# A change to a kernel

A Trainium2 kernel in raw Bass. Each change is traced through the code before it is run; then its result is given, and at the end why.

## The inputs

The reference program's inputs, by name, type and shape:

~~~text
L0_attn_x: float32 [2, 2048, 512]
L0_attn_q_w: float32 [512, 512]
L0_attn_k_w: float32 [32, 512]
L0_attn_v_w: float32 [32, 512]
L0_attn_o_w: float32 [512, 512]
L0_ffn_router_logits: float32 [512, 8]
L0_ffn_gating_einsum: float32 [8, 2, 512, 512]
L0_ffn_linear: float32 [8, 512, 512]
L0_ffn_per_expert_scale: float32 [8]
L0_ffn_router_scale: float32 [512]
L1_attn_W_in: float32 [512, 1536]
L1_attn_b_in: float32 [1536]
L1_attn_W_out: float32 [512, 512]
L1_attn_b_out: float32 [512]
L1_attn_gamma: float32 [512]
L1_attn_beta: float32 [512]
L1_ffn_gate_w: float32 [1408, 512]
L1_ffn_up_w: float32 [1408, 512]
L1_ffn_down_w: float32 [512, 1408]
L1_ffn_gate_s: float32 [1408]
L1_ffn_up_s: float32 [1408]
L1_ffn_down_s: float32 [512]
~~~

## The kernel

This version passes the check below. Parts that the changes do not touch are left out, as marked.

~~~python
from contextlib import ExitStack
import concourse.bass as bass
from concourse import mybir
F32 = mybir.dt.float32
F32R = mybir.dt.float32r
I32 = mybir.dt.int32
U32 = mybir.dt.uint32
ALU = mybir.AluOpType
ACT = mybir.ActivationFunctionType
AX = mybir.AxisListType
P = 128
B, S, D = 2, 2048, 512
T = B * S
NT = T // P
DC = D // P
E, H = 8, 512
TOPK = 2
SLOT_TILES = T * TOPK // P + E
USED_TILES = SLOT_TILES - 1
SLOTS = USED_TILES * P
# ... lines 21 to 23 left out
IC = INTER // P
# ... lines 25 to 27 left out
WPIECES = 6
WPIECE = 2 * H
class Memory:
# ... lines 31 to 34 left out
    def sb(self, name, shape, dt=F32):
        return self.ctx.enter_context(self.nc.sbuf_tensor(f"{self.stage}_{name}", shape, dt))
# ... lines 37 to 46 left out
    def sems(self, name, n):
        return [self.sem(f"{name}{k}") for k in range(n)]
def looped(eng, n, unroll, step, head=False):
    rounds = n // unroll
    for k in range(unroll if head else 0):
        step(k, k, 0, False)
    with eng.Fori(1 if head else 0, rounds - 1) as i:
        for k in range(unroll):
            step(i * unroll + k, k, i, False)
    for k in range(unroll):
        step((rounds - 1) * unroll + k, k, rounds - 1, True)
def spread(ap, n, axis=2):
    wide = ap.unsqueeze(axis)
# ... lines 60 to 62 left out
def warm(pe, const, to, n):
    for _ in range(n):
        pe.matmul(to, const["ident"][:], const["ones"][:], start=True, stop=True, skip_group_check=True)
def setup_stage(nc, const):
    with ExitStack() as ctx:
        mem = Memory(nc, ctx, "setup")
# ... lines 69 to 71 left out
        def _(pool):
            pool.memset(const["ident"][:], 0.0).then_inc(filled, 1)
# ... lines 74 to 77 left out
            pool.affine_select(out=const["ident"][:], in_=const["ident"][:], compare_op=ALU.not_equal, fill=1.0,
                               base=0, pattern=[[-1, P]], channel_multiplier=1).then_inc(picked, 1)
            pool.affine_select(out=const["before"][:], in_=const["before"][:], compare_op=ALU.is_gt, fill=0.0,
                               base=0, pattern=[[1, P]], channel_multiplier=-1).then_inc(picked, 1)
            pool.wait_ge(picked, 2)
# ... lines 83 to 90 stand in the diff
        mv = mem.sb("mv", [P, 2, 2])
        var = mem.sb("var", [P, NT])
        sd = mem.sb("sd", [P, NT])
        rstd = mem.sb("rstd", [P, NT])
        wl = mem.sb("wl", [P, DC, E])
        rs = mem.sb("rs", [P, DC])
        wr = mem.sb("wr", [P, DC, E])
        esc = mem.sb("esc", [P, E])
        small = {n: mem.sb(n, [P, NT]) for n in
                 ("ms", "msd", "rr", "top1", "top2", "at1", "at2", "gap", "egap", "den")}
# ... lines 101 to 106 stand in the diff
                "oh": block_of(4, TOPK), "part": block_of(4 + TOPK, TOPK)}
        both = lgT[:, (4 + 2 * TOPK) * W:(5 + 2 * TOPK) * W, :].rearrange("p w (e t) -> p (w e) t", t=NT)
        wide["lg"] = mem.sb("lg", [P, NT, E])
        iota_e = mem.sb("iota_e", [P, E])
        iota_e8 = mem.sb("iota_e8", [P, E])
# ... lines 112 to 114 left out
        tiles = mem.sb("tiles", [P, E])
        lower = mem.sb("lower", [P, E, E])
        end = mem.sb("end", [P, E])
        base = mem.sb("base", [P, E])
# ... lines 119 to 122 left out
        token, slotf, tilef, rowf = (mem.sb(n, [P, TOPK * NT]) for n in ("token", "slotf", "tilef", "rowf"))
        in_tile, in_row = mem.sb("in_tile", [P, TOPK * NT, SLOT_TILES], F32R), mem.sb("in_row", [P, TOPK * NT, P], F32R)
        tr = mem.ps("tr", [P, 2, D])
        lg_ps = mem.ps("lg", [P, NT, E])
        pre_ps = mem.ps("pre", [P, E, NT])
        tot_ps = mem.ps("tot", [P, E, NT])
        rows_ps = mem.ps("rows", [P, SLOT_TILES])
# ... lines 130 to 136 stand in the diff
        bn_rdy, mv_rdy, sd_rdy, rstd_rdy, y_rdy, tr_rdy, yT_rdy, lgT_rdy, lgT_kept, lg_rdy = (
            mem.sem(n) for n in ("bn_rdy", "mv_rdy", "sd_rdy", "rstd_rdy", "y_rdy", "tr_rdy", "yT_rdy", "lgT_rdy", "lgT_kept", "lg_rdy"))
        step_done, msd_rdy, gap_rdy, egap_rdy, both_rdy, summed, totals_rdy, ranked, tile_rdy, token_rdy, row_rdy, rows_rdy, tab_rdy, turned = (
# ... lines 140 to 170 stand in the diff
        def _(pool):
            pool.iota(iota_e[:], [[1, E]], base=0, channel_multiplier=0, allow_small_or_imprecise_dtypes=True).then_inc(iotas, 1)
# ... lines 173 to 179 stand in the diff
                pool.memset(flip[:, e:e + 1], 0.0 if e == E - 1 else (-1.0) ** e).then_inc(iotas, 1)
                pool.memset(upto[:, e:e + 1], 0.0 if e == E - 1 else 1.0).then_inc(iotas, 1)
                pool.memset(follow[:, e:e + 1], e + 2.0 if e + 2 < E else 0.0).then_inc(iotas, 1)
            pool.memset(within[:], 1.0).then_inc(ones_set, 1)
            pool.memset(inside[:], 1.0).then_inc(ones_set, 1)
            pool.memset(below[:], float(P)).then_inc(ones_set, 1)
            pool.wait_ge(ones_set, 3)
            pool.affine_select(out=within[:], in_=within[:], compare_op=ALU.is_gt, fill=0.0, base=0,
                               pattern=[[NT, EH], [1, NT]], channel_multiplier=-1).then_inc(picked, 1)
            pool.affine_select(out=inside[:], in_=inside[:], compare_op=ALU.is_gt, fill=0.0, base=NT,
                               pattern=[[NT, EH]], channel_multiplier=-1).then_inc(picked, 1)
            pool.affine_select(out=below[:], in_=below[:], compare_op=ALU.is_gt, fill=0.0, base=0,
                               pattern=[[1, E], [-1, E]], channel_multiplier=0).then_inc(picked, 1)
            pool.wait_ge(picked, 2)
            pool.affine_select(out=within[:], in_=within[:], compare_op=ALU.is_ge, fill=0.0, base=0,
                               pattern=[[-NT, EH], [0, NT]], channel_multiplier=1).then_inc(picked, 1)
            pool.affine_select(out=inside[:], in_=inside[:], compare_op=ALU.is_ge, fill=0.0, base=0,
                               pattern=[[-NT, EH]], channel_multiplier=1).then_inc(picked, 1)
            for n in range(WPIECES):
                pool.wait_ge(neg_rdy, n + 1)
                pool.dma_start(piece(box["lo"], n).bitcast(F32), box["raw"][:, n % 2, :], accum_op=ALU.add).then_inc(wlo_in[n % 2], 16)
            for k in range(2):
                pool.wait_ge(wlo_in[k], 16 * (WPIECES // 2))
        @block.scalar
        def _(act):
            def deviation(t, k):
                act.wait_ge(mv_rdy, t + 1)
                act.activation(sd[:, bass.ds(t, 1)], mv[:, k % 2, 1:2], ACT.Sqrt, bias=const["eps"][:]).then_inc(sd_rdy, 1)
            def step(t, k, i, last):
                if not (last and k == NX - 1):
                    deviation(t + 1, k + 1)
# ... lines 211 to 224 stand in the diff
            act.activation(small["egap"][:], small["gap"][:], ACT.Exp).then_inc(egap_rdy, 1)
            for n in range(WPIECES):
                act.wait_ge(raw_in[n], 16)
                act.activation(piece(box["hi"], n), piece(box["lo"], n).bitcast(F32), ACT.Copy).then_inc(whi_rdy, 1)
# ... lines 229 to 231 left out
                act.activation(box["raw"][:, n % 2, :], piece(box["hi"], n).bitcast(F32), ACT.Copy, scale=-1.0).then_inc(neg_rdy, 1)
        @block.tensor
        def _(pe):
            def turn(t, k):
                pe.wait_ge(y_rdy, t + 1)
                pe.wait_ge(yT_rdy, t + 3)
                for c in range(DC):
                    ins = pe.transpose(tr[:, k % 2, c * P:(c + 1) * P], yb[:, k % NX, c * P:(c + 1) * P], const["ident"][:])
                ins.then_inc(tr_rdy, 1)
            def step(t, k, i, last):
                pe.wait_ge(yT_rdy, t + 5)
                pe.wait_ge(lgT_kept, t + 1)
                for c in range(DC):
                    ins = pe.matmul(lgT_ps[k % 2], wr[:, c, :], yT[:, k % 2, c * P:(c + 1) * P],
                                    start=(c == 0), stop=(c == DC - 1), skip_group_check=True)
                ins.then_inc(lgT_rdy, 1)
                if not (last and k >= NX - 2):
                    turn(t + 2, k + 2)
            if not given:
                pe.sem_inc(yT_rdy, 4)
                pe.sem_inc(lgT_kept, 2)
                pe.wait_ge(wr_rdy, DC)
                turn(0, 0)
# ... lines 255 to 263 stand in the diff
                ins = pe.matmul(tot_cols[:, h:h + 1], both[:, es, :], const["ones"][:, 0:1], start=True, stop=True)
            ins.then_inc(summed, 1)
            pe.matmul(pre_ps[:], const["before"][:], both, start=True, stop=True)
            pe.wait_ge(picked, 5)
            pe.wait_ge(totals_rdy, 1)
# ... lines 269 to 273 left out
            for c in range(5):
                ins = pe.matmul(tab_ps[:, c, :], tabf[0:SLOT_TILES, c:c + 1], const["ident"][0:SLOT_TILES, 0:SLOT_TILES], start=True, stop=True, skip_group_check=True)
            ins.then_inc(turned, 1)
            for q in range(TOPK * NT):
# ... lines 278 to 280 left out
                ins = pe.matmul(rows_ps[:], in_row[:, q, :], in_tile[:, q, :], start=(q == 0), stop=(q == TOPK * NT - 1))
            ins.then_inc(rows_rdy, 1)
        @block.vector
        def _(dve):
            steps = [0]
            def then(ins):
                steps[0] += 1
                ins.then_inc(step_done, 1)
                dve.wait_ge(step_done, steps[0])
            def router():
                dve.wait_ge(w_in, 48)
# ... lines 292 to 298 stand in the diff
            def keep_variance(t, k):
                dve.wait_ge(mv_rdy, t + 1)
                dve.tensor_copy(var[:, bass.ds(t, 1)], mv[:, k % 2, 1:2])
            def step(t, k, i, last):
                ahead = not (last and k == NX - 1)
                kn = (k + 1) % NX
                if ahead:
                    stats(t + 1, kn, i + (1 if kn == 0 else 0))
                    dve.wait_ge(bn_rdy, t + 2)
                dve.wait_ge(sd_rdy, t + 1)
                dve.reciprocal(rstd[:, bass.ds(t, 1)], sd[:, bass.ds(t, 1)]).then_inc(rstd_rdy, 1)
# ... lines 310 to 316 stand in the diff
                if ahead:
                    keep_variance(t + 1, kn)
            if given:
                dve.wait_ge(iotas, 2)
                lg = given
            else:
# ... lines 323 to 325 left out
                moments(0, 0)
                keep_variance(0, 0)
                looped(dve, NT, NX, step)
                then(dve.tensor_tensor(small["ms"][:], rstd[:], rstd[:], ALU.mult))
                then(dve.tensor_tensor(small["ms"][:], small["ms"][:], var[:], ALU.mult))
# ... lines 331 to 337 stand in the diff
            oh = [wide["oh"][:, k * NT:(k + 1) * NT, :] for k in range(TOPK)]
            def best(values, top, at, onehot):
                then(dve.tensor_reduce(top[:], values[:], AX.X, ALU.max))
                then(dve.tensor_tensor(wide["eq"][:], values[:], spread(top[:], E), ALU.is_equal))
                then(dve.scalar_tensor_tensor(wide["cand"][:], wide["eq"][:], -float(E), spread(iota_e8[:], NT, 1), ALU.mult, ALU.add))
                then(dve.tensor_reduce(at[:], wide["cand"][:], AX.X, ALU.min))
                then(dve.tensor_tensor(onehot[:], spread(at[:], E), spread(iota_e[:], NT, 1), ALU.is_equal))
# ... lines 345 to 352 left out
            then(dve.tensor_tensor(wide["part"][:], wide["oh"][:], spread(esc[:], TOPK * NT, 1), ALU.mult))
# ... lines 354 to 359 left out
            then(dve.tensor_reduce(base[:], lower[:], AX.X, ALU.add))
            dve.scalar_tensor_tensor(end[:], base[:], 1.0 / P, tiles[:], ALU.mult, ALU.add).then_inc(step_done, 1)
            steps[0] += 1
            then(dve.tensor_tensor(wide["pos"][:], pre_ps[:].rearrange("p e t -> p t e"), spread(base[:], NT, 1), ALU.add))
            for k in range(TOPK):
# ... lines 365 to 373 left out
            def hot(n):
# ... lines 375 to 378 left out
                dve.tensor_tensor(in_tile[:, q, :], in_tile[:, q, :].bitcast(F32), spread(token[:, q], SLOT_TILES), ALU.mult).then_inc(token_rdy, 1)
            dve.wait_ge(iotas, 7 + 3 * E)
# ... lines 381 to 390 left out
            dve.tensor_scalar(tab[1], tab[1], float(WPIECES * WPIECE), None, ALU.mult).then_inc(tab_rdy, 1)
# ... lines 392 to 407 left out
def expert_stage(nc, stage, const, yn, ys, w_experts, box, plan, tested=None):
    with ExitStack() as ctx:
        mem = Memory(nc, ctx, stage)
        w_hi, w_lo, raw = box["hi"], box["lo"], box["raw"]
        AHEAD, NX = 8, 4
        xb = mem.sb("xb", [P, AHEAD * D])
# ... lines 414 to 423 left out
        at = mem.ps("at", [P, 2, H])
# ... lines 425 to 430 left out
        raw_in, w_rdy, hi_w = mem.sems("raw_in", 2), mem.sem("w_rdy"), mem.sem("hi_w")
        rows_rdy, x_in, st, hi_next = mem.sem("rows_rdy"), mem.sems("x_in", AHEAD), mem.sems("st", 2), mem.sem("hi_next")
# ... lines 433 to 439 left out
        def _(pool):
            def follower(j):
                return pool.value_load(plan["next"][0:1, 0, bass.ds(j, 1)], min_val=0, max_val=E - 1)
            def gather(j, m, before=None):
                pool.tensor_copy(rows[:, m:m + 1], plan["rows"][:, bass.ds(j, 1)]).then_inc(rows_rdy, 1)
# ... lines 445 to 448 left out
                ).then_inc(x_in[m], 16)
                return loaded
            def load(e, n):
                pool.dma_start(raw[:, n % 2, :], w_experts[bass.ds(e, 1), :, n, :].rearrange("a p m -> (a p) m")).then_inc(raw_in[n % 2], 16)
            def refill(j, e):
                with pool.If(e > 0):
# ... lines 455 to 458 left out
                    for n in range(WPIECES):
                        pool.wait_ge(raw_in[n % 2], read * (16 * WPIECES // 2) + 16 * (n // 2 + 1))
                        part = bass.ds(off + n * WPIECE, WPIECE)
                        pool.tensor_tensor(w_hi[:, part], raw[:, n % 2, :], const["ones"][:, 0:1].to_broadcast([P, WPIECE]), ALU.mult).then_inc(hi_w, 1)
                        pool.wait_ge(hi_w, read * WPIECES + (n + 1))
                        pool.tensor_tensor(w_lo[:, part], raw[:, n % 2, :], w_hi[:, part].bitcast(F32), ALU.subtract).then_inc(w_rdy, 1)
                        pool.wait_ge(w_rdy, e * WPIECES + (n + 1))
# ... lines 466 to 469 left out
            pool.sem_inc(w_rdy, WPIECES)
# ... lines 471 to 490 left out
            for s in range(2):
                pool.wait_ge(raw_in[s], 16 * ((E - 2) * WPIECES // 2 + 1))
        @block.sync
        def _(sp):
            sp.sem_inc(st[0], 16)
            sp.sem_inc(st[1], 16)
            def step(j, k, i, last):
                if tested and k == 0 and not last:
                    sp.wait_ge(ever_rdy, i + 1)
                    sp.dma_start(raw_c[:], ffn_w[:, bass.ds(i, 1), :].rearrange("p a d -> p (a d)")).then_inc(c_in, 16)
                    sp.dma_start(ffn_kept[:, bass.ds(i, 1), :], ffn_w[:, bass.ds(i, 1), :]).then_inc(c_kept, 16)
                sp.wait_ge(ob_rdy, j + 1)
                sp.dma_start(ys[bass.ds(j * P, P), :], ob[:, k, :]).then_inc(st[k], 16)
# ... lines 504 to 510 left out
        def _(pe):
            warm(pe, const, tr[:, 0, 0:P], 14)
            used = pe.value_load(plan["used"][0:1, 0:1], min_val=FULL, max_val=NTL)
            def where_used(j, matmuls, done):
                if isinstance(j, int) and j >= FULL:
                    with pe.If(used > j):
                        matmuls()
                    with pe.Else():
                        pe.sem_inc(done, 1)
                else:
                    matmuls()
            def turn_rows(j, m, i):
                k = m % 2
                pe.wait_ge(x_in[m], 16 * (i + 1))
# ... lines 525 to 528 left out
            def up(j, m):
                need = pe.value_load(plan["tile"][0:1, 0, bass.ds(j, 1)], min_val=1, max_val=E)
                off = pe.value_load(plan["tile"][0:1, 1, bass.ds(j, 1)], min_val=0, max_val=WPIECES * WPIECE)
                pe.wait_ge(w_rdy, need * WPIECES)
# ... lines 533 to 560 left out
            pe.sem_inc(xlo_rdy, 2)
            pe.sem_inc(alo_rdy, 2)
            pe.sem_inc(ac_rdy, 1)
            pe.sem_inc(dn_rdy, 2)
# ... lines 565 to 568 left out
            def pair(j, m, i):
# ... lines 570 to 592 left out
        def _(act):
            def x_part(j, m):
                act.wait_ge(tr_rdy, j + 1)
                act.activation(x_hi[:, m, :], tr[:, m % 2, :], ACT.Copy).then_inc(xhi_rdy, 1)
# ... lines 597 to 599 left out
            def a_part(j, k):
                act.wait_ge(at_rdy, j + 1)
                act.activation(a_hi[:, k, :], at[:, k, :], ACT.Copy).then_inc(ahi_rdy, 1)
            def out(j, k, i):
                act.wait_ge(dn_rdy, j + 3)
                act.wait_ge(st[k], 16 * (i + 1))
                act.activation(ob[:, k, :], dn[:, k, :], ACT.Copy).then_inc(ob_rdy, 1)
# ... lines 607 to 610 left out
            def pair(j, m, i):
# ... lines 612 to 619 left out
                if tested:
                    act.wait_ge(c_in, i * 16 + 16)
                    act.activation(hi_c[:], raw_c[:], ACT.Copy).then_inc(chi_rdy, 1)
# ... lines 623 to 637 left out
        def _(dve):
# ... lines 639 to 644 left out
            def a_part(j, k):
                dve.wait_ge(ahi_rdy, j + 1)
                dve.tensor_tensor(a_lo[:, k, :], at[:, k, :], a_hi[:, k, :].bitcast(F32), ALU.subtract).then_inc(alo_rdy, 1)
# ... lines 648 to 653 left out
            def pair(j, m, i):
# ... lines 655 to 667 left out
            with dve.Fori(0, PAIRS // 2 - 1) as r:
                for n in range(2):
                    pair(r * 4 + (2 * n + 2), 2 * n + 2, r * 2 + n)
            for n in range(2 * (PAIRS // 2 - 1), PAIRS):
                pair(2 * n + 2, 2 * n + 2, n)
# ... lines 673 to 685 left out
def projection_stage(nc, stage, const, x, x_new, joined, q_w, k_w, v_w, q_parts, kst, v, spare):
    with ExitStack() as ctx:
        mem = Memory(nc, ctx, stage)
# ... lines 689 to 691 left out
        NX, NGB, NY, NQB = 8, 6, 2, 4
        AHEAD = GA
        spare = spare.rearrange("p t a b -> p t (a b)")
        raw_q, raw_kv = spare[:, 0:DC, :], spare[:, DC, :].rearrange("p (c f) -> p c f", c=DC)
        xb = spare[:, DC + 1:DC + 1 + NX, :]
        gb = spare[:, DC + 1 + NX:DC + 1 + NX + TOPK * NGB, :].rearrange("p (n k) d -> p n k d", k=TOPK)
        yb = mem.sb("yb", [P, NY, D])
# ... lines 699 to 709 left out
        names = ("kv_in", "kvhi_rdy", "kvlo_rdy", "qwhi_rdy", "qwlo_rdy", "ones_rdy", "one_rdy", "x_rdy", "bn_rdy", "mv_rdy", "sd_rdy",
                 "rs_rdy", "shift_rdy", "y_rdy", "tr_rdy", "hi_rdy", "lo_rdy", "q_rdy", "qhi_rdy", "qlo_rdy", "kv_rdy", "khi_rdy", "klo_rdy",
                 "vT_rdy", "v_rdy", "v_kept")
        sm = {n: mem.sem(n) for n in names}
        w_in, x_in, g_in, x_st, q_st = (mem.sems(n, k) for n, k in (("w_in", DC), ("x_in", NX), ("g_in", NGB), ("x_st", NX), ("q_st", NQB)))
        block = ctx.enter_context(nc.Block())
        def tile_of(buf, t):
            return buf[:, t // GA % 2, :, t % GA * P:(t % GA + 1) * P]
# ... lines 718 to 724 stand in the diff
            def reload(t):
                sp.wait_ge(sm["y_rdy"], t + 1)
                sp.wait_ge(x_st[t % NX], 16 * (t // NX + 1))
                load(t + NX)
            def query(s):
# ... lines 730 to 738 left out
            for t in range(NX):
                load(t)
            for t in range(AHEAD + 3):
                keep(t)
            for s in range(NT):
                if s + AHEAD + 3 < NT:
                    keep(s + AHEAD + 3)
# ... lines 746 to 756 left out
        def _(pool):
            def gather(t):
                if t >= NGB:
                    pool.wait_ge(sm["x_rdy"], t - NGB + 1)
                for k in range(TOPK):
                    pool.indirect_dma_start(
                        gb[:, t % NGB, k, :], None, ys, bass.IndirectOffsetOnAxis(ap=plan["slot"][:, k, t:t + 1], axis=0),
# ... lines 764 to 769 left out
        def _(pe):
            def turn(t):
                pe.wait_ge(sm["y_rdy"], t + 1)
                if t >= 2:
                    pe.wait_ge(sm["lo_rdy"], t - 1)
                for c in range(DC):
                    ins = pe.transpose(tr[:, t % 2, c * P:(c + 1) * P], yb[:, t % NY, c * P:(c + 1) * P], const["ident"][:])
# ... lines 777 to 821 left out
        def _(act):
# ... lines 823 to 827 left out
            def normalise(t):
# ... lines 829 to 831 left out
                act.activation(yb[:, t % NY, :], xb[:, t % NX, :], ACT.Identity, bias=shift[:, t % 2:t % 2 + 1], scale=rs[:, t % 2:t % 2 + 1]).then_inc(sm["y_rdy"], 1)
            def high(t):
# ... lines 834 to 836 left out
                act.activation(tile_of(y_hi, t), tr[:, t % 2, :].rearrange("p (c m) -> p c m", c=DC), ACT.Copy).then_inc(sm["hi_rdy"], 1)
            def weights_kv():
                act.wait_ge(sm["kv_in"], 64)
                act.activation(wkv_hi[:], raw_kv, ACT.Copy).then_inc(sm["kvhi_rdy"], 1)
            def weights_q(c):
                act.wait_ge(w_in[c], 16)
                act.activation(wq_hi[:, c, :], raw_q[:, c, :], ACT.Copy).then_inc(sm["qwhi_rdy"], 1)
            def keys_values(g):
                act.wait_ge(sm["kv_rdy"], g + 1)
                act.activation(kst[0:3 * HD, g * QW:(g + 1) * QW], kv_ps[0:3 * HD, :], ACT.Copy).then_inc(sm["khi_rdy"], 1)
                if g:
                    act.wait_ge(sm["v_rdy"], g)
                act.activation(vT[:], kv_ps[3 * HD:, :], ACT.Copy).then_inc(sm["vT_rdy"], 1)
            def values(g):
                act.wait_ge(sm["v_rdy"], g + 1)
                act.activation(v[:, g * GA:(g + 1) * GA, :], v_ps[:], ACT.Copy).then_inc(sm["v_kept"], 1)
            def query(s):
# ... lines 854 to 857 left out
                act.activation(q_hi[:, k, :], q_ps[:, s % 2, :], ACT.Copy).then_inc(sm["qhi_rdy"], 1)
# ... lines 859 to 892 left out
        def _(dve):
            def stats(t):
                xk, w = xb[:, t % NX, :], plan["weight"]
                dve.wait_ge(x_in[t % NX], 16 * (t // NX + 1))
                dve.wait_ge(g_in[t % NGB], 16 * TOPK * (t // NGB + 1))
# ... lines 898 to 905 left out
            def scales(t):
                k = t % 2
                dve.wait_ge(sm["sd_rdy"], t + 1)
                if t >= 2:
                    dve.wait_ge(sm["y_rdy"], t - 1)
# ... lines 911 to 980 left out
def attention_stage(nc, stage, const, q_parts, kst, v, attn, o_w, w_hi, w_lo):
    with ExitStack() as ctx:
        mem = Memory(nc, ctx, stage)
# ... lines 984 to 996 left out
        q_in = [mem.sems(f"q_in{k}_", 2) for k in range(2)]
        m_in = mem.sems("m_in", 2)
        fold_in = mem.sems("fold_in", len(FOLD_AFTER))
# ... lines 1000 to 1010 left out
        PER_HALF = QT // BATCH
        AHEAD = 2 * BATCH + SBANKS
        def turn_due(c, i):
            half, at = divmod(c + 3, PER_HALF)
# ... lines 1015 to 1026 left out
        def _(sp):
            def load(x):
                n, h = divmod(x, 2)
                k = n % 2
                for r, part in enumerate((0, 0, 1)):
                    src = q_parts[part, h * HALF * HD:(h + 1) * HALF * HD, n * P:(n + 1) * P].rearrange("(h d) q -> d h q", d=HD)
                    sp.dma_start(qst[r * HD:(r + 1) * HD, k, h * HALF:(h + 1) * HALF, :].bitcast(F32), src).then_inc(q_in[k][h], 16)
# ... lines 1034 to 1052 left out
        def _(pe):
            pe.sem_inc(p_rdy, SBANKS)
# ... lines 1055 to 1081 left out
            def turn(half):
                pe.wait_ge(neg_rdy, half + 1)
                bank = am_bank(("turn", half))
                pe.transpose(am[0:HALF, bank, 0:P], neg[:], const["ident"][:]).then_inc(mT_rdy, 1)
# ... lines 1086 to 1103 left out
            for c in range(-LEAD // BATCH, BATCHES):
# ... lines 1105 to 1117 left out
                half, at = divmod(c, PER_HALF)
# ... lines 1119 to 1133 left out
        def _(act):
            act.sem_inc(pv_rdy, RING)
            act.sem_inc(pair_rdy, RING // 2)
            act.wait_ge(w_in, 16 * DC)
            for c in range(DC):
                act.activation(w_hi[:, c, :], raw[:, c, :], ACT.Copy).then_inc(whi_rdy, 1)
            def keep_values(half):
# ... lines 1141 to 1143 left out
                act.activation(vals[:, half % SETS, :], pv[:, 0, :], ACT.Copy).then_inc(vals_kept, 1)
            def keep_sums(half):
# ... lines 1146 to 1149 left out
                act.activation(whole[:, half % 2, :], pv[:, 1, :], ACT.Copy).then_inc(sums_kept, 1)
            for s in range(PIECES_ALL):
# ... lines 1152 to 1159 left out
                half, at = divmod(c, PER_HALF)
# ... lines 1161 to 1193 left out
        def _(dve):
# ... lines 1195 to 1205 left out
            def keep(half):
                n, h = divmod(half, 2)
                turned = am[0:HALF, am_slot["turn", half] % MBANKS, 0:P]
                dve.wait_ge(mT_rdy, half + 1)
                if half:
                    dve.wait_ge(m_in[1 - h], n * 32 + (32 if h else 0))
                dve.tensor_copy(mT[:, 0, :], turned).then_inc(hi_kept, 1)
                dve.wait_ge(hi_kept, half + 1)
                dve.tensor_tensor(mT[:, 1, :], turned, mT[:, 0, :].bitcast(F32), ALU.subtract).then_inc(mT_kept, 1)
# ... lines 1215 to 1226 left out
            for c in range(-LEAD // BATCH, BATCHES):
                for i in range(2 * BATCH):
# ... lines 1229 to 1231 left out
                    if turn_due(c, i) is not None:
                        keep(turn_due(c, i))
                half, at = divmod(c + PER_HALF, PER_HALF)
                if at == 0 and 0 <= half < HALVES:
                    lowest(half)
                half, at = divmod(c - 2 * PER_HALF - 1, PER_HALF)
                if half >= 0:
                    for piece in SHARES_AT[at]:
                        shares(half, piece)
                    if at == 2:
# ... lines 1242 to 1246 left out
def output_stage(nc, stage, const, attn, w_hi, w_lo, x, x_new, scale, logits_w, yn, logits_out):
    with ExitStack() as ctx:
        mem = Memory(nc, ctx, stage)
        NX = 4
        a_hi = mem.sb("a_hi", [P, 2, D], F32R)
        a_lo = mem.sb("a_lo", [P, 2, D], F32R)
        xb = mem.sb("xb", [P, NX, D])
        ob = mem.sb("ob", [P, NX, D])
        yb = mem.sb("yb", [P, NX, D])
# ... lines 1256 to 1263 left out
        x_in, x_st, y_st = mem.sems("x_in", NX), mem.sems("x_st", NX), mem.sems("y_st", NX)
        w_in, wr_rdy, ms_done, msd_rdy = (mem.sem(n) for n in ("w_in", "wr_rdy", "ms_done", "msd_rdy"))
        hi_rdy, lo_rdy, pr_rdy, o_rdy = (mem.sem(n) for n in ("hi_rdy", "lo_rdy", "pr_rdy", "o_rdy"))
        bn_rdy, mv_rdy, sd_rdy, rstd_rdy, y_rdy, tr_rdy, yT_rdy, lg_rdy = (
            mem.sem(n) for n in ("bn_rdy", "mv_rdy", "sd_rdy", "rstd_rdy", "y_rdy", "tr_rdy", "yT_rdy", "lg_rdy"))
        block = ctx.enter_context(nc.Block())
        def rows(t):
            return attn[:, t:t + 1].rearrange("p a h m -> p a (h m)")
        @block.sync
        def _(sp):
            def load(t):
# ... lines 1275 to 1281 stand in the diff
            for t in range(1, NX):
                load(t)
            for t in range(NT):
                sp.wait_ge(o_rdy, t + 1)
                sp.dma_start(x_new[t * P:(t + 1) * P, :], ob[:, t % NX, :]).then_inc(x_st[t % NX], 16)
                if t + NX < NT:
                    load(t + NX)
                if t:
                    keep(t - 1)
            keep(NT - 1)
            for k in range(NX):
                sp.wait_ge(x_st[k], 16 * (NT // NX))
                sp.wait_ge(y_st[k], 16 * (NT // NX))
        @block.scalar
        def _(act):
            def high(t):
                if t >= 2:
                    act.wait_ge(pr_rdy, t - 1)
                act.activation(a_hi[:, t % 2, :].unsqueeze(1), rows(t), ACT.Copy).then_inc(hi_rdy, 1)
            def turned(t):
                act.wait_ge(tr_rdy, t + 1)
                if t >= 2:
                    act.wait_ge(lg_rdy, t - 1)
                act.activation(yT[:, t % 2, :], tr[:, t % 2, :], ACT.Copy).then_inc(yT_rdy, 1)
# ... lines 1306 to 1321 left out
        def _(dve):
            def low(t):
                dve.wait_ge(hi_rdy, t + 1)
                dve.tensor_tensor(a_lo[:, t % 2, :].unsqueeze(1), rows(t), a_hi[:, t % 2, :].bitcast(F32).unsqueeze(1), ALU.subtract).then_inc(lo_rdy, 1)
            def add(t):
                k = t % NX
                dve.wait_ge(pr_rdy, t + 1)
                dve.wait_ge(x_in[k], 16 * (t // NX + 1))
                if t >= NX:
                    dve.wait_ge(x_st[k], 16 * (t // NX))
                dve.tensor_tensor(ob[:, k, :], pr[:, t % 2, :], xb[:, k, :], ALU.add).then_inc(o_rdy, 1)
# ... lines 1333 to 1335 left out
            def normalise(t):
                k = t % NX
                dve.wait_ge(rstd_rdy, t + 1)
                if t >= NX:
                    dve.wait_ge(y_st[k], 16 * (t // NX))
                    dve.wait_ge(tr_rdy, t - NX + 1)
                dve.tensor_scalar(yb[:, k, :], ob[:, k, :], mv[:, t, 0:1], rstd[:, t:t + 1], ALU.subtract, ALU.mult).then_inc(y_rdy, 1)
# ... lines 1343 to 1369 left out
            dve.wait_ge(lg_rdy, NT)
            dve.tensor_tensor(logits_out[:], lg[:], spread(rr[:], E), ALU.mult)
        @block.tensor
        def _(pe):
# ... lines 1374 to 1382 left out
            def turn(t):
                pe.wait_ge(y_rdy, t + 1)
# ... lines 1385 to 1389 left out
            def logits(t):
# ... lines 1391 to 1396 left out
                ins.then_inc(lg_rdy, 1)
# ... lines 1398 to 1408 left out
GF = 4
FW = GF * P
FIRST = 2
GROUPS = [(0, FIRST)] + [(t, GF) for t in range(FIRST, NT - GF + 1, GF)] + [(NT - FIRST, FIRST)]
PIECES_W = 3 * IC
def ffn_stage(nc, stage, const, x, joined, weights, low_seen, flag, gate_s, up_s, down_s, x_out):
    with ExitStack() as ctx:
        mem = Memory(nc, ctx, stage)
        NX, NY, NO = 2 * GF, GF, GF
# ... lines 1418 to 1420 left out
        xb, yb, ob = mem.sb("xb", [P, NX, D]), mem.sb("yb", [P, NY, D]), mem.sb("ob", [P, NO, D])
# ... lines 1422 to 1428 left out
        x_in, gu_in, d_in, st = mem.sems("x_in", NX), mem.sems("gu_in", IC), mem.sems("d_in", IC), mem.sems("st", NO)
        s_in, ds_in, ds_rdy, cmp_rdy, flag_rdy = (mem.sem(n) for n in ("s_in", "ds_in", "ds_rdy", "cmp_rdy", "flag_rdy"))
        one_rdy, x_rdy, bn_rdy, mv_rdy, sd_rdy, rstd_rdy, y_rdy, tr_rdy, hi_rdy, lo_rdy = (
            mem.sem(n) for n in ("one_rdy", "x_rdy", "bn_rdy", "mv_rdy", "sd_rdy", "rstd_rdy", "y_rdy", "tr_rdy", "hi_rdy", "lo_rdy"))
        g_rdy, u_rdy, sg_rdy, h_rdy, hhi_rdy, hlo_rdy, dn_rdy, o_half, o_rdy = (
            mem.sem(n) for n in ("g_rdy", "u_rdy", "sg_rdy", "h_rdy", "hhi_rdy", "hlo_rdy", "dn_rdy", "o_half", "o_rdy"))
        if joined:
            ys, plan = joined
            NGB = GF
            gb = mem.sb("gb", [P, NGB, TOPK, D])
            g_in = mem.sems("g_in", NGB)
# ... lines 1440 to 1446 left out
        def columns(t):
            at = t if t < FIRST else (t - FIRST) % GF
# ... lines 1449 to 1452 left out
        def _(sp):
            def load(t):
                sp.dma_start(xb[:, t % NX, :], x[bass.ds(t * P, P), :]).then_inc(x_in[t % NX], 16)
            for t in range(FIRST):
                load(t)
            for m in range(IC):
                sp.dma_start(w[:, both(m), :].bitcast(F32), weights[:, both(m), :]).then_inc(gu_in[m], 16)
                if m == 0:
                    for to, src in ((gs, gate_s), (us, up_s)):
                        sp.dma_start(to[:], src).then_inc(s_in, 16)
                    if joined:
                        sp.wait_ge(g_in[0], 16 * TOPK)
# ... lines 1465 to 1473 left out
            for t in range(NT):
                sp.wait_ge(o_rdy, t + 1)
                sp.dma_start(x_out[bass.ds(t * P, P), :], ob[:, t % NO, :]).then_inc(st[t % NO], 16)
# ... lines 1477 to 1491 left out
        def _(pe):
            pe.sem_inc(h_rdy, 2)
            def turn(t, k):
                pe.wait_ge(y_rdy, t + 1)
# ... lines 1496 to 1528 left out
            def step(g, first, n, following, exact):
                pe.wait_ge(lo_rdy, first + n)
                for m in range(IC):
                    if isinstance(g, int) and g == 0:
                        pe.wait_ge(gu_in[m], 16)
                    up(g, m, n * P, exact)
                after = [(first + n + j, (FIRST + j) % NY) for j in range(following)]
                down(g, first, 0, exact)
                for tile, slot in after[0:2]:
                    turn(tile, slot)
                down(g, first + 1, 1, exact, after[2:4])
                for j in range(2, n):
                    down(g, first + j, j, exact)
# ... lines 1542 to 1560 left out
        def _(act):
# ... lines 1562 to 1565 left out
            def high(t):
                act.wait_ge(tr_rdy, t + 1)
                act.activation(y_hi[:, :, columns(t)], tr[:, t % 2, :].rearrange("p (c m) -> p c m", c=DC), ACT.Copy).then_inc(hi_rdy, 1)
# ... lines 1569 to 1572 left out
            def part(g, m):
                n = GROUPS[g][1] * P
                act.wait_ge(h_rdy, g * IC + m + 3)
                act.activation(h_hi[:, m, 0:n], hf[:, m % 2, 0:n], ACT.Copy).then_inc(hhi_rdy, 1)
# ... lines 1577 to 1592 left out
        def _(dve):
            def stats(t):
                xk, k = xb[:, t % NX, :], t % NY
                dve.wait_ge(x_in[t % NX], 16 * (t // NX + 1))
                if joined:
                    share = plan["weight"]
                    dve.wait_ge(g_in[t % NGB], 16 * TOPK * (t // NGB + 1))
# ... lines 1600 to 1604 left out
            def moments(t):
                k = t % NY
                dve.wait_ge(bn_rdy, t + 1)
                if t >= NY:
                    dve.wait_ge(y_rdy, t - NY + 1)
# ... lines 1610 to 1614 left out
            def normalise(t):
# ... lines 1616 to 1619 left out
                dve.tensor_scalar(yb[:, k, :], xb[:, t % NX, :], mv[:, k, 0:1], rstd[:, k:k + 1], ALU.subtract, ALU.mult).then_inc(y_rdy, 1)
# ... lines 1621 to 1636 left out
            def output(t):
# ... lines 1638 to 1643 left out
                dve.tensor_tensor(ob[:, k, :], ob[:, k, :], xb[:, t % NX, :], ALU.add).then_inc(o_rdy, 1)
# ... lines 1645 to 1682 left out
def keyvalue_stage(nc, stage, const, x, w_kv, w_qT, w_out, b_kv, b_q, b_out, gamma, beta, beta_row, angles, x_out):
    with ExitStack() as ctx:
        mem = Memory(nc, ctx, stage)
        NB = QT
        HR = ROT // 2
        NX = 4
        xb = mem.sb("xb", [P, NX, D])
# ... lines 1690 to 1724 left out
        w_in, x_in, xs_in, cs_in, o_st = (mem.sems(n, k) for n, k in (("w_in", DC), ("x_in", 2), ("xs_in", NX), ("cs_in", 2), ("o_st", 2)))
# ... lines 1726 to 1730 left out
        def _(sp):
            def load(t):
                sp.dma_start(xb[:, t % 2, :], x[bass.ds(t * P, P), :]).then_inc(x_in[t % 2], 16)
            def load_angles(t):
                sp.dma_start(cs[:, t % 2, :], angles[bass.ds(t % NB * P, P), :]).then_inc(cs_in[t % 2], 16)
# ... lines 1736 to 1758 left out
            def reload(t):
                sp.dma_start(xb[:, t % NX, :], x[bass.ds(t * P, P), :]).then_inc(xs_in[t % NX], 16)
# ... lines 1761 to 1768 left out
            for t in range(NT):
                sp.wait_ge(sm["ob_rdy"], t + 1)
                sp.dma_start(x_out[bass.ds(t * P, P), :], ob[:, t % 2, :]).then_inc(o_st[t % 2], 16)
# ... lines 1772 to 1897 left out
        def _(act):
# ... lines 1899 to 1905 left out
            def normalise(t):
# ... lines 1907 to 1910 left out
                act.activation(y2[:, k, :], xb[:, k, :], ACT.Identity, bias=shift_x[:, t, 1:2], scale=rs[:, k, 1:2]).then_inc(sm["y2_rdy"], 1)
            def high(t):
# ... lines 1913 to 1916 left out
                act.activation(t_hi[:, k, :], tr[:, k, :], ACT.Copy).then_inc(sm["thi_rdy"], 1)
            def keep(t):
                act.activation(yT[:, t, :], tr[:, t % 2, :], ACT.Copy).then_inc(sm["yT_rdy"], 1)
            def weight(c):
                act.wait_ge(w_in[c], 16)
                act.activation(wk_hi[:, c, :], raw[:, 2 * c:2 * c + 2, :].rearrange("p h d -> p (h d)"), ACT.Copy, scale=gam[:, c:c + 1]).then_inc(sm["whi_rdy"], 1)
# ... lines 1923 to 1931 left out
            def mixed(b, m):
                act.wait_ge(sm["m_rdy"], b * DC + m + 1)
                act.activation(m_hi[b][:, m, :], m_ps[:], ACT.Copy, scale=gam[:, m:m + 1]).then_inc(sm["mhi_rdy"], 1)
            def high_again(t):
# ... lines 1936 to 1939 left out
                act.activation(t_hi[:, t % 2, :], yT[:, t, :], ACT.Copy).then_inc(sm["ohi_rdy"], 1)
# ... lines 1941 to 1970 left out
            def whole(t):
                act.wait_ge(xs_in[t % NX], 16 * (t // NX + 1))
                act.wait_ge(sm["scale_rdy"], t + 1)
                act.activation(xb[:, t % NX, :], xb[:, t % NX, :], ACT.Identity, bias=shift_x[:, t, 0:1], scale=scale_x[:, t:t + 1]).then_inc(sm["xy_rdy"], 1)
# ... lines 1975 to 1984 left out
        def _(dve):
            def stats(t):
                k = t % 2
                dve.wait_ge(x_in[k], 16 * (t // 2 + 1))
                dve.bn_stats(bn[:, k, :], xb[:, k, :]).then_inc(sm["bn_rdy"], 1)
# ... lines 1990 to 2121 left out
            for t in range(NT):
# ... lines 2123 to 2138 left out
                dve.tensor_tensor(ob[:, k, :], ob[:, k, :], xb[:, t % NX, :], ALU.add).then_inc(sm["ob_rdy"], 1)
# ... lines 2140 to 2145 left out
def build(nc, a, out):
    def scratch(name, shape):
        return nc.dram_tensor(name, shape, F32, kind="Internal").ap()
    x = [a["x"]] + [scratch(f"x{n}", (T, D)) for n in range(1, 5)]
    yn, ys = scratch("yn", (T, D)), scratch("ys", (SLOTS, D))
    q_parts = scratch("q_parts", (2, HEADS * HD, T))
    ffn_kept = scratch("ffn_kept", (P, USED_TILES // 2 - 1, D))
    with ExitStack() as ctx:
        mem = Memory(nc, ctx, "all")
        const = {"ident": mem.sb("ident", [P, P]), "before": mem.sb("before", [P, P]), "ones": mem.sb("ones", [P, P]), "eps": mem.sb("eps", [P, 1])}
        plan = {"slot": mem.sb("slot", [P, TOPK, NT], U32), "weight": mem.sb("weight", [P, TOPK, NT])}
# ... lines 2157 to 2159 left out
        def experts(n, src, given=None, tested=None):
            with ExitStack() as weights:
# ... lines 2162 to 2164 left out
                box = {"hi": held.sb("hi", [P, 2 * WPIECES * WPIECE], F32R), "lo": held.sb("lo", [P, 2 * WPIECES * WPIECE], F32R),
                       "raw": held.sb("raw", [P, 2, WPIECE])}
                routing_stage(nc, f"route{n}", const, src, a["router_scale"], a["router_w"], a["expert_scale"], a["experts"], box, yn, tables, given)
                expert_stage(nc, f"expert{n}", const, yn, ys, a["experts"], box, tables, tested)
# ... lines 2169 to 2171 left out
        with ExitStack() as attended:
# ... lines 2173 to 2175 left out
            with ExitStack() as attention:
                held = Memory(nc, attention, "attention")
                kst, v = held.sb("kst", [P, T], F32R), held.sb("v", [P, NT, HD])
                projection_stage(nc, "project", const, x[0], x[1], (ys, plan), a["q_w"], a["k_w"], a["v_w"], q_parts, kst, v, attn)
                attention_stage(nc, "attend", const, q_parts, kst, v, attn, a["o_w"], ow_hi, ow_lo)
            output_stage(nc, "output", const, attn, ow_hi, ow_lo, x[1], x[2], a["router_scale"], a["router_w"], yn, logits)
# ... lines 2182 to 2186 left out
def layout(np, i):
    def chunked(w):
        return w.reshape(w.shape[0] // P, P, -1).transpose(1, 0, 2)
    def blocks(w):
        return chunked(w).reshape(P, DC, IC, P).transpose(0, 2, 1, 3).reshape(P, IC, D)
    def column(v):
        return v.reshape(-1, P).T
    gate_up = i["L0_ffn_gating_einsum"].transpose(0, 3, 1, 2).reshape(E, DC, P, WPIECE).transpose(0, 2, 1, 3)
    down = i["L0_ffn_linear"].reshape(E, H // P // 2, 2, P, D).transpose(0, 3, 1, 2, 4).reshape(E, P, H // P // 2, WPIECE)
    turned = np.concatenate([np.arange(0, ROT, 2), np.arange(1, ROT, 2), np.arange(ROT, D)])
    w_in, b_in = (i[n].reshape(-1, 3, D)[:, :, turned].reshape(-1, 3 * D) for n in ("L1_attn_W_in", "L1_attn_b_in"))
    gate_and_up = np.stack([blocks(i["L1_ffn_gate_w"].T), blocks(i["L1_ffn_up_w"].T)], axis=2).reshape(P, 2 * IC, D)
    ffn_w = np.concatenate([gate_and_up, chunked(i["L1_ffn_down_w"].T), np.zeros((P, USED_TILES // 2 - 1 - PIECES_W, D), np.float32)], axis=1)
# ... lines 2200 to 2206 stand in the diff
        "o_w": i["L0_attn_o_w"].T.reshape(2, HALF // 2, 2, HD, D).transpose(1, 3, 0, 2, 4).reshape(P, DC, D),
        "ffn_w": ffn_w,
        "gate_s": column(i["L1_ffn_gate_s"]), "up_s": column(i["L1_ffn_up_s"]), "down_s": i["L1_ffn_down_s"],
        "kv_w": chunked(w_in[:, D:]).reshape(P, 2 * DC, D), "qT_w": chunked(w_in[:, :D].T), "out_w": chunked(i["L1_attn_W_out"][turned]),
        "kv_b": b_in[0, D:], "q_b": column(b_in[0, :D]), "out_b": i["L1_attn_b_out"],
# ... lines 2212 to 2214 left out
def kernel(**inputs):
# ... lines 2216 to 2221 left out
    out = nc.dram_tensor("out_dram", (T, D), F32, kind="ExternalOutput").ap()
    build(nc, drams, out)
    r = run_bass_kernel_spmd(nc, [{f"{n}_dram": v for n, v in arrays.items()}], core_ids=[0])
    return r.results[0]["out_dram"].reshape(B, S, D)
~~~

## The check

Each version is built for the chip and then run in the instruction-level simulator with its race detector on. The run must end, and the outputs must be finite and agree with the reference within bounds. A version can fail by a data race, a semaphore race, a deadlock, NaN or inf, wrong values, a read of memory that it has not written, or a refusal by the build. The simulator fills memory that was never written with NaN and refuses most reads of bytes that still belong to an earlier tile.

## Change 1, to the kernel above

~~~diff
--- before.py
+++ after.py
@@ -83,8 +83,7 @@
 def routing_stage(nc, stage, const, x, scale, logits_w, expert_scale, w_experts, box, yn, plan, given=None):
     with ExitStack() as ctx:
         mem = Memory(nc, ctx, stage)
-        NX = 4
-        xb = mem.sb("xb", [P, NX, D])
+        NX = 8
         yb = mem.sb("yb", [P, NX, D])
         yT = mem.sb("yT", [P, 2, D])
         bn = mem.sb("bn", [P, 2, 6])
@@ -101,6 +100,8 @@
         gain, share = mem.sb("gain", [P, TOPK, NT]), mem.sb("share", [P, TOPK, NT])
         lgT = mem.sb("lgT", [P, NT, P])
         W = NT * E // P
+        packed = mem.sb("packed", [P, NT // 4, P])
+        xb = lgT[:].rearrange("p (n a) b -> p n (a b)", n=NX)
         def block_of(k, n=1):
             return lgT[:, k * W:(k + n) * W, :].rearrange("p w (t e) -> p (w t) e", e=E)
         wide = {"eq": block_of(0), "cand": block_of(1), "left": block_of(2), "pos": block_of(3),
@@ -130,7 +131,7 @@
         tab_ps = mem.ps("tab", [1, 5, SLOT_TILES])
         lgT_ps = [t[0:E].rearrange("e t f -> e (t f)")[:, 0:P] for t in (pre_ps, tot_ps)]
         tot_cols, count_ps = tot_ps[:, 0, 0:E // EH], tot_ps[:, 1, 0:E]
-        x_in, y_st, raw_in = mem.sems("x_in", NX), mem.sems("y_st", NX), mem.sems("raw_in", WPIECES)
+        x_in, y_st, raw_in = mem.sems("x_in", NX // 2), mem.sems("y_st", NX // 2), mem.sems("raw_in", WPIECES)
         whi_rdy, neg_rdy, wlo_in, next_in = mem.sem("whi_rdy"), mem.sem("neg_rdy"), mem.sems("wlo_in", 2), mem.sem("next_in")
         HOT = 8
         w_in, wr_rdy, iotas, ones_set, picked = (mem.sem(n) for n in ("w_in", "wr_rdy", "iotas", "ones_set", "picked"))
@@ -140,31 +141,32 @@
             mem.sem(n) for n in ("step_done", "msd_rdy", "gap_rdy", "egap_rdy", "both_rdy", "summed", "totals_rdy", "ranked",
                                  "tile_rdy", "token_rdy", "row_rdy", "rows_rdy", "tab_rdy", "turned"))
         block = ctx.enter_context(nc.Block())
+        y_rows = yn.rearrange("(p t) d -> p t d", t=NT)
         def piece(buf, n):
             return buf[:, n * WPIECE:(n + 1) * WPIECE]
         @block.sync
         def _(sp):
-            def load(t, k):
-                sp.dma_start(xb[:, k, :], x[bass.ds(t * P, P), :]).then_inc(x_in[k], 16)
+            def load(pair, k):
+                sp.dma_start(xb[:, 2 * k:2 * k + 2, :], x[:, bass.ds(pair * 2, 2), :]).then_inc(x_in[k], 16)
             if not given:
-                for t in range(NX):
-                    load(t, t)
-                    sp.sem_inc(y_st[t], 16)
+                for pair in range(NX // 2):
+                    load(pair, pair)
+                    sp.sem_inc(y_st[pair], 16)
                 sp.dma_start(wl[:], logits_w).then_inc(w_in, 16)
                 sp.dma_start(rs[:], scale).then_inc(w_in, 16)
             sp.dma_start(esc[:], expert_scale.partition_broadcast(P)).then_inc(w_in, 16)
-            def step(t, k, i, last):
-                sp.wait_ge(y_rdy, t + 1)
+            def step(pair, k, i, last):
+                sp.wait_ge(y_rdy, pair * 2 + 2)
                 if not last:
-                    load(t + NX, k)
-                sp.dma_start(yn[bass.ds(t * P, P), :], yb[:, k, :]).then_inc(y_st[k], 16)
+                    load(pair + NX // 2, k)
+                sp.dma_start(y_rows[:, bass.ds(pair * 2, 2), :], yb[:, 2 * k:2 * k + 2, :]).then_inc(y_st[k], 16)
             if not given:
-                looped(sp, NT, NX, step)
+                looped(sp, NT // 2, NX // 2, step)
             for n in range(2 * WPIECES):
                 arrived = raw_in[n] if n < WPIECES else next_in
                 sp.dma_start(piece(box["lo"], n).bitcast(F32), w_experts[n // WPIECES, :, n % WPIECES, :]).then_inc(arrived, 16)
             if not given:
-                for k in range(NX):
+                for k in range(NX // 2):
                     sp.wait_ge(y_st[k], 16 * (NT // NX + 1))
             sp.wait_ge(next_in, 16 * WPIECES)
         @block.gpsimd
@@ -173,7 +175,7 @@
             pool.iota(iota_e8[:], [[1, E]], base=E, channel_multiplier=0, allow_small_or_imprecise_dtypes=True).then_inc(iotas, 1)
             pool.iota(iota_tile[:], [[1, SLOT_TILES]], base=0, channel_multiplier=0, allow_small_or_imprecise_dtypes=True).then_inc(iotas, 1)
             pool.iota(iota_row[:], [[1, P]], base=0, channel_multiplier=0, allow_small_or_imprecise_dtypes=True).then_inc(iotas, 1)
-            pool.iota(token[:], [[0, TOPK], [P, NT]], base=0, channel_multiplier=1, allow_small_or_imprecise_dtypes=True).then_inc(iotas, 1)
+            pool.iota(token[:], [[0, TOPK], [1, NT]], base=0, channel_multiplier=NT, allow_small_or_imprecise_dtypes=True).then_inc(iotas, 1)
             pool.iota(number[:], [[0, 1]], base=0, channel_multiplier=1, allow_small_or_imprecise_dtypes=True).then_inc(iotas, 1)
             pool.iota(number1[:], [[0, 1]], base=1, channel_multiplier=1, allow_small_or_imprecise_dtypes=True).then_inc(iotas, 1)
             for e in range(E):
@@ -211,14 +213,15 @@
                 act.wait_ge(tr_rdy, t + 1)
                 act.activation(yT[:, k % 2, :], tr[:, k % 2, :], ACT.Copy).then_inc(yT_rdy, 1)
                 if not (isinstance(t, int) and t == 0):
-                    keep(t - 1, (k - 1) % 2)
-            def keep(t, k):
+                    keep(t - 1, (k - 1) % 2, (k - 1) % 4, (k - 1) // 4 + (NX // 4) * i)
+            def keep(t, k, group, rank):
                 act.wait_ge(lgT_rdy, t + 1)
-                act.activation(lgT[0:E, bass.ds(t, 1), :], lgT_ps[k].unsqueeze(1), ACT.Copy).then_inc(lgT_kept, 1)
+                at = 32 * group
+                act.activation(packed[at:at + E, bass.ds(rank, 1), :], lgT_ps[k].unsqueeze(1), ACT.Copy).then_inc(lgT_kept, 1)
             if not given:
                 deviation(0, 0)
                 looped(act, NT, NX, step, head=True)
-                keep(NT - 1, (NT - 1) % 2)
+                keep(NT - 1, (NT - 1) % 2, (NT - 1) % 4, (NT - 1) // 4)
                 act.wait_ge(step_done, 3)
                 act.activation(small["msd"][:], small["ms"][:], ACT.Sqrt).then_inc(msd_rdy, 1)
             act.wait_ge(gap_rdy, 1)
@@ -255,9 +258,13 @@
                 turn(1, 1)
                 looped(pe, NT, NX, step)
                 pe.wait_ge(lgT_kept, NT + 2)
-                for t in range(NT):
-                    ins = pe.transpose(lg_ps[:, t, :], lgT[0:E, t, :], const["ident"][0:E, 0:E])
-                ins.then_inc(lg_rdy, 1)
+                for group in range(4):
+                    at = 32 * group
+                    if group:
+                        pe.wait_ge(lg_rdy, group)
+                    for rank in range(NT // 4):
+                        ins = pe.transpose(lg_ps[:, rank * 4 + group, :], packed[at:at + E, rank, :], const["ident"][at:at + E, at:at + E])
+                    ins.then_inc(lg_rdy, 1)
             pe.wait_ge(both_rdy, 1)
             halves = [slice(h * EH, (h + 1) * EH) for h in range(E // EH)]
             for h, es in enumerate(halves):
@@ -292,7 +299,7 @@
                 for c in range(DC):
                     dve.tensor_scalar(wr[:, c, :], wl[:, c, :], rs[:, c:c + 1], float(D) ** -0.5, ALU.mult, ALU.mult).then_inc(wr_rdy, 1)
             def stats(t, k, i):
-                dve.wait_ge(x_in[k], 16 * (i + 1))
+                dve.wait_ge(x_in[k // 2], 16 * (i + 1))
                 dve.bn_stats(bn[:, k % 2, :], xb[:, k, :]).then_inc(bn_rdy, 1)
             def moments(t, k):
                 dve.bn_aggr(mv[:, k % 2, :], bn[:, k % 2, :]).then_inc(mv_rdy, 1)
@@ -310,7 +317,8 @@
                 if ahead:
                     moments(t + 1, kn)
                 dve.wait_ge(rstd_rdy, t + 1)
-                dve.wait_ge(y_st[k], 16 * (i + 1))
+                if k % 2 == 0:
+                    dve.wait_ge(y_st[k // 2], 16 * (i + 1))
                 dve.wait_ge(yT_rdy, t + 1)
                 dve.tensor_scalar(yb[:, k, :], xb[:, k, :], mv[:, k % 2, 0:1], rstd[:, bass.ds(t, 1)],
                                   ALU.subtract, ALU.mult).then_inc(y_rdy, 1)
@@ -331,7 +339,7 @@
                 then(dve.tensor_scalar(small["ms"][:], small["ms"][:], RMS_EPS, None, ALU.add))
                 dve.wait_ge(msd_rdy, 1)
                 then(dve.reciprocal(small["rr"][:], small["msd"][:]))
-                dve.wait_ge(lg_rdy, 1)
+                dve.wait_ge(lg_rdy, 4)
                 dve.wait_ge(iotas, 2)
                 lg = wide["lg"]
                 then(dve.tensor_tensor(lg[:], lg_ps[:], spread(small["rr"][:], E), ALU.mult))
@@ -718,7 +726,7 @@
         @block.sync
         def _(sp):
             def load(t):
-                sp.dma_start(xb[:, t % NX, :], x[bass.ds(t * P, P), :]).then_inc(x_in[t % NX], 16)
+                sp.dma_start(xb[:, t % NX, :], x[:, t, :]).then_inc(x_in[t % NX], 16)
             def keep(t):
                 sp.wait_ge(sm["x_rdy"], t + 1)
                 sp.dma_start(x_new[bass.ds(t * P, P), :], xb[:, t % NX, :]).then_inc(x_st[t % NX], 16)
@@ -1275,7 +1283,7 @@
                 sp.dma_start(xb[:, t % NX, :], x[t * P:(t + 1) * P, :]).then_inc(x_in[t % NX], 16)
             def keep(t):
                 sp.wait_ge(y_rdy, t + 1)
-                sp.dma_start(yn[t * P:(t + 1) * P, :], yb[:, t % NX, :]).then_inc(y_st[t % NX], 16)
+                sp.dma_start(yn.rearrange("(p t) d -> p t d", t=NT)[:, t, :], yb[:, t % NX, :]).then_inc(y_st[t % NX], 16)
             load(0)
             sp.dma_start(wl[:], logits_w).then_inc(w_in, 16)
             sp.dma_start(rs[:], scale).then_inc(w_in, 16)
@@ -2200,7 +2208,7 @@
     inv_freq = np.float32(1.0) / np.float32(10000.0) ** (np.arange(0, ROT, 2, dtype=np.float32) / np.float32(ROT))
     turns = np.arange(S, dtype=np.float32)[:, None] * inv_freq[None, :]
     return {
-        "x": i["L0_attn_x"].reshape(T, D),
+        "x": chunked(i["L0_attn_x"].reshape(T, D)),
         "router_scale": column(i["L0_ffn_router_scale"]), "router_w": chunked(i["L0_ffn_router_logits"]),
         "expert_scale": i["L0_ffn_per_expert_scale"], "experts": np.concatenate([gate_up, down], axis=2),
         "q_w": chunked(i["L0_attn_q_w"].T), "k_w": chunked(i["L0_attn_k_w"].T), "v_w": chunked(i["L0_attn_v_w"].T),
~~~

### Trace

1. Hunks in order.
   - `routing_stage`: `NX` 4 to 8, own `xb` dropped, `yb` doubles.
   - New `packed` [P,8,128]; `xb` becomes a view of `lgT`.
   - `x_in` and `y_st` now take `NX // 2`, still 4 semaphores each.
   - `y_rows` view of `yn`; sync loads and stores two tiles per DMA.
   - `token` iota becomes p*NT + t.
   - ACT `keep` writes `packed` at partition 32*group, slot rank.
   - PE does 4 groups of 8 transposes into `lg_ps`, with `lg_rdy` waits.
   - DVE `stats`, the `y_st` wait and the `lg_rdy` wait change.
   - The projection load, the output-stage `yn` store and the host layout of `x` change.

2. Host and token order. T=4096, NT=32. `chunked` gives x[p,t,:] = token t*128+p. The routing load `x[:, bass.ds(pair * 2, 2), :]` puts tile t in its slot with the same tokens as before. Projection's `x[:, t, :]` is the same tile as the old `bass.ds(t * P, P)`. `x[1]` onward stay (T,D) scratch, and `output_stage` gets `x[1]`. The second routing call's source argument is not printed, but with `given` set no load touches it.

3. `yn` order. Does every writer agree with the reader? `y_rows` sends (p,t) to row p*32+t, and the output stage uses the same rearrangement. `token` at q=k*32+t is t+32p: p=0 gives 0..31, p=127 gives 4064..4095, the same value set 0..4095, so the F32R table holds no larger number than before. The gather row therefore names the right row of `yn`. `plan["slot"]` stays indexed by (p,k,t), so the residual join is untouched.

4. The alias. `lgT` [P,32,128] is 4096 floats per partition; `xb` is 8*512=4096. `"p (n a) b -> p n (a b)"` with n=8, a=4 is contiguous. ACT no longer writes `lgT`. Can the `wide` blocks overwrite an `xb` tile still needed? The first such write comes after `dve.wait_ge(lg_rdy, 4)`. PE reaches that only after `lgT_kept` 34, so after all `lgT_rdy`, all `turn`s, and `y_rdy` 32, which the last reader of `xb` raises. All loads were waited through `x_in` by the DVE itself. This closes.

5. Sync loop. `looped(sp, 16, 4, step)` has 4 rounds. Pair 0 waits `y_rdy` 2, loads pair 4 into k=0, stores pair 0. Pair 7 (i=1,k=3) waits 16 and loads pair 11. Pairs 12..15 are `last`, without loads. The highest load is pair 11+4=15. Reload of tiles 2k,2k+1 follows both normalises, whose tiles' `bn_stats` came earlier and were confirmed by `bn_rdy` waits.

6. `x_in` counts. Tile 8: `stats(8, 0, 1)` waits `x_in[0]` at 32, from pair 0 and pair 4. Tile 9 waits 32 as well. Could the third load's partial counts meet the wait? It is issued only after `y_rdy` 10, past both waits. One DMA is in flight per semaphore, so 16 means landed.

7. `y_st` counts. It starts at 16. At t=8, k=0, i=1 the DVE waits 32, the store of pair 0. Odd k skips, but the even k before it in the same queue waited for the store of both halves. The store of pair 4 follows `y_rdy` 10, after that wait. The end value is 16+4*16=80, and the final wait is 16*(4+1)=80. No hang: at t=8 the needed store was issued once `y_rdy` reached 2 and needs nothing later.

8. `yb` reuse against PE. The DVE at t waits `yT_rdy` t+1; with 4 pre-increments that means tile t-4 has been turned and copied, so tile t-8 is free. PE's `yb[:, k % NX]` with k+2 gives (t+2)%8, matching. Parity slots `k % 2` keep working since 8 is even.

9. `keep` indices. Head round: t=1..7 give tile 0..6, ranks 0,0,0,0,1,1,1 and groups 0,1,2,3,0,1,2. In Fori i=1,k=0: tile 7, group (-1)%4=3, rank -1+2=1, right. i=2,k=5: tile 20, group 0, rank 1+4=5, right. Last round i=3,k=7: tile 30, group 2, rank 7. The final call is `keep(31, 1, 3, 7)`. In the dynamic loop i starts at 1, so rank stays nonnegative. ACT moves 8 partitions from start 0 to starts 0, 32, 64, 96, each a quadrant start.

10. Transposes. Group g reads `packed[32g:32g+8, rank, :]`, written for all ranks 0..7, and `ident[32g:32g+8, 32g:32g+8]`, a diagonal block and so an 8x8 identity. Both operands start on the same row tile. Output `lg_ps[:, rank*4+group, :]` is tile t = 4*rank+group, matching step 9; rank 7 group 3 is 31. The groups are four row tiles writing one bank (32*8*4=1024 bytes). The Trainium skill's PSUM page says TensorE writes from different row tiles into one bank collide unless synchronised. Is that ordered? `pe.wait_ge(lg_rdy, group)` holds each later group until the previous group's last transpose completed, and matmuls complete in program order. Closed. Within a group the row tile is the same. The bits cleared by each transpose matter to none, since nothing accumulates there.

11. `lg_rdy` goes 1,2,3,4, one increment per group on PE; DVE waits 4. No other increment is printed, and each PE wait has exactly one way to be met. DVE reads `lg_ps` after the last write. The later PE work waits `both_rdy`.

12. Space. The change is -8192 (`xb`) +8192 (`yb`) +4096 (`packed`) = +4096 bytes. Large items: `box` 49152+49152+8192=106496; `in_tile` 64*72*4=18432; `in_row` 32768; `lgT` 16384; `yb` 16384; `yT` 4096; `packed` 4096. Sum 198656. Printed small ones (`small` 1280, `lg` 1024, four token tables 1024, constants about 1540, `plan` 512, gain/share 512, statistics and weights about 800, the E-sized tables about 500) bring it to about 206000. Against about 212992 usable (208 KiB on the SBUF page), near 7000 remain for the left-out tables: the iota rows are 288 and 512, `within` a few hundred, logits 1024 and plan tables in the same range. It likely fits, but the exact total cannot be formed.

13. Weighing. The riskiest new access is four row tiles writing the single `lg_ps` bank, closed by `pe.wait_ge(lg_rdy, group)`; the `lgT` alias closes by `dve.wait_ge(lg_rdy, 4)`. The row permutation is consistent among both writers and the gather. The only residual is a build refusal for space. A pass is expected.

Verdict before the run: it passes the check (chance of passing: 86 in 100).

### Result

The version passed the check.

## Why change 1 passed

A near version failed with a data race:

~~~text
PsumBankConflict: PSUM bank conflict (core 0): PE WRITE(route0_lg_ps) and the earlier PE WRITE(route0_lg_ps) both use PSUM bank 2, partitions 0-31, and nothing orders them: the earlier instruction is PE instruction #257 and engine PE is only synchronized with PE instructions through #256. PSUM collision: two Tensor Engine matmuls from different row tiles (stationary operands at SBUF partitions 0 and 32, tiling mode 32x128) write the same PSUM bank quadrant (partitions 0-127 and 0-127) without ordering. The PE array runs different row tiles of one tiling mode concurrently; on trn2 this is NRT error 1004 (PSUM_COLLISION) at 4 or more fp32 columns per matmul and silently wrong sums at 1-2 colum [cut]
~~~

From that version to this one:

~~~diff
--- before.py
+++ after.py
@@ -259,8 +259,11 @@
                 looped(pe, NT, NX, step)
                 pe.wait_ge(lgT_kept, NT + 2)
-                for t in range(NT):
-                    at = 32 * (t % 4)
-                    ins = pe.transpose(lg_ps[:, t, :], packed[at:at + E, t // 4, :], const["ident"][at:at + E, at:at + E])
-                ins.then_inc(lg_rdy, 1)
+                for group in range(4):
+                    at = 32 * group
+                    if group:
+                        pe.wait_ge(lg_rdy, group)
+                    for rank in range(NT // 4):
+                        ins = pe.transpose(lg_ps[:, rank * 4 + group, :], packed[at:at + E, rank, :], const["ident"][at:at + E, at:at + E])
+                    ins.then_inc(lg_rdy, 1)
             pe.wait_ge(both_rdy, 1)
             halves = [slice(h * EH, (h + 1) * EH) for h in range(E // EH)]
@@ -337,5 +340,5 @@
                 dve.wait_ge(msd_rdy, 1)
                 then(dve.reciprocal(small["rr"][:], small["msd"][:]))
-                dve.wait_ge(lg_rdy, 1)
+                dve.wait_ge(lg_rdy, 4)
                 dve.wait_ge(iotas, 2)
                 lg = wide["lg"]
~~~

The place most likely to break is `lg_ps`. The logits now lie in `packed` at partitions 0, 32, 64 and 96, so the transposes back use four row tiles of the PE array, and all of them write one PSUM bank: 32 tiles × 8 experts × 4 bytes = 1024 bytes per partition.

The rule comes from the PSUM page and the message alike: different row tiles of one tiling mode may not write one bank quadrant at the same time, and software must order them.

The near version ran `for t in range(NT)` with `at = 32 * (t % 4)`, so neighbouring transposes changed row tile with no wait between them. Its message names `route0_lg_ps` written twice by PE, stationary operands at partitions 0 and 32, and PE synchronised only through #256 when #257 was the earlier write. That fits the first two transposes, likely t=0 and t=1.

The passing version takes one row tile per group. `ins.then_inc(lg_rdy, 1)` sits on a group's last transpose, and `pe.wait_ge(lg_rdy, group)` holds the next group until it has completed. Matmuls complete in program order, so that one increment covers all eight. DVE then waits for 4 before it reads. Inside a group the row tile stays the same, so queue order is enough.

On a chip. No chip run of this version is shown, and a pass in the simulator leaves that open.

The trace in hindsight. The forecast was right. Step 10 decided it: it named the four row tiles in one bank and closed them with `pe.wait_ge(lg_rdy, group)`.

Step 6 says that the third load on `x_in[0]` follows `y_rdy` 10, "past both waits", and that one DMA is in flight per semaphore. Both hold: the second load on `x_in[0]` is issued after `y_rdy` 2, which likewise follows both waits for 16.

Step 12 rested on left-out allocations and estimated the small tables; the pass settles that the build finds room. Steps 2 and 3 could not see the gather of `yn` or the later callers; the pass settles those values too.

To carry over. When a change spreads small matmul or transpose operands over partitions 0, 32, 64 and 96, check that those of one tiling mode writing one PSUM bank quadrant have a completion wait or an explicit drain wherever the row tile changes, since TensorE queue order does not cover that case.
